# A change to a kernel

A Trainium2 kernel in raw Bass. Each change is traced through the code before it is run; then its result is given, and at the end why.

## The inputs

From the reference program:

~~~python
kernel_name = 'mk_conv_preact_d4_conv_nhwc256_0eda12'
~~~

The reference program's inputs, by name, type and shape:

~~~text
x: float32 [8, 32, 32, 256]
L0_conv_Wq: float32 [256, 256]
L0_conv_Wk: float32 [256, 256]
L0_conv_Wv: float32 [256, 256]
L0_conv_Wo: float32 [256, 256]
L0_conv_ln_g: float32 [32]
L0_conv_ln_b: float32 [32]
L1_conv_W_up: float32 [1024, 256]
L1_conv_conv_w: float32 [512, 1, 4]
L1_conv_conv_b: float32 [512]
L1_conv_Wq: float32 [128, 4, 4]
L1_conv_Wk: float32 [128, 4, 4]
L1_conv_Wv: float32 [128, 4, 4]
L1_conv_W_i: float32 [8, 1536]
L1_conv_b_i: float32 [8]
L1_conv_W_f: float32 [8, 1536]
L1_conv_b_f: float32 [8]
L1_conv_norm_w: float32 [512]
L1_conv_skip: float32 [512]
L1_conv_W_down: float32 [256, 512]
L2_conv_qkv_w: float32 [768, 256]
L2_conv_qkv_b: float32 [768]
L2_conv_proj_w: float32 [256, 256]
L2_conv_proj_b: float32 [256]
L2_conv_rpb: float32 [8, 13, 13]
L3_conv_w_qkv: float32 [768, 256]
L3_conv_w_qn: float32 [32]
L3_conv_w_kn: float32 [32]
L3_conv_w_wp: float32 [16, 256]
L3_conv_b_wp: float32 [16]
L3_conv_w_on: float32 [256]
L3_conv_w_out: float32 [256, 256]
~~~

## The kernel

This version passes the check below. Parts that the changes do not touch are left out, as marked.

~~~python
import concourse.bass as bass
from concourse import mybir
from contextlib import ExitStack
import numpy as np
F32 = mybir.dt.float32
BF16 = mybir.dt.bfloat16
ALU = mybir.AluOpType
ACT = mybir.ActivationFunctionType
AX = mybir.AxisListType
B, SIDE, C = 8, 32, 256
T = SIDE * SIDE
P = 128
NT = T // P
HALVES = C // P
ROWS = P // SIDE
NH = 8
HD = C // NH
BANK = 512
# ... lines 19 to 22 left out
WIN = 7
NEG = -1.0e30
MASKW = (2 * (NT - 1) * ROWS + ROWS) * SIDE
class Layer:
    def __init__(self, nc, ctx, tag):
        self.nc, self.ctx, self.tag, self.sems = nc, ctx, tag, []
        self.ps = ctx.enter_context(nc.psum_tensor(tag + "_psum", [P, 8 * BANK], F32))
    def sb(self, name, shape, dt=F32):
        return self.ctx.enter_context(self.nc.sbuf_tensor(self.tag + "_" + name, shape, dt))
    def sem(self, name):
        s = self.ctx.enter_context(self.nc.semaphore(self.tag + "_" + name))
        self.sems.append(s)
        return s
# ... lines 36 to 43 left out
        self.sem, self.n = sem, 0
# ... lines 45 to 50 left out
def shape_constants():
# ... lines 52 to 56 left out
    half = 1.0 / 10000.0 ** np.linspace(0.0, 1.0, HD // 2)
    angle = np.repeat(half, 2).astype(f)
    sign = np.where(part % 2 == 0, -1.0, 1.0)[:, None]
    turn = np.tile(angle, P // HD)[:, None] * np.arange(2 * SIDE - 1, dtype=f)[None, :]
    c["rot_table"] = np.concatenate([np.cos(turn), np.sin(turn) * sign], 1).astype(f)
    decay = np.log(1.0 - 2.0 ** (-2.0 - 5.0 * np.arange(NH) / NH))
    rel = np.arange(MASKW // SIDE) - (NT - 1) * ROWS
# ... lines 64 to 66 left out
    by_col = HD ** -0.5 / np.sqrt(line)
    c["decay"] = (np.exp(d[:, None] * decay[None, :, None, None]) * by_col[None, :, None, :]).reshape(P, NH * MASKW).astype(f)
    by_row = np.repeat(1.0 / np.sqrt(line), HD, 0).reshape(HALVES, P, SIDE)
    c["row_scale"] = by_row.transpose(1, 0, 2).reshape(P, HALVES * SIDE).astype(f)
    c["group_mean"] = np.kron(np.eye(P // 8), np.full((8, 8), 1.0 / 8.0)).astype(f)
    c["head_mean"] = np.kron(np.eye(P // HD), np.full((HD, HD), 1.0 / HD)).astype(f)
# ... lines 73 to 83 left out
    c["strip_pick"] = np.kron(np.eye(IT), np.ones((32, 1))).astype(f)
# ... lines 85 to 117 left out
def groupnorm(nc, L, g, x_in, xn, bank, b, load=None):
    with nc.Block() as block:
# ... lines 120 to 124 left out
        def _(dve):
# ... lines 126 to 135 left out
            nc.vector.tensor_tensor(g.mv[:, :, 1], g.mv[:, :, 1], g.sq[:, :], ALU.add).then_inc(g.chan, 1)
# ... lines 137 to 141 left out
            nc.vector.tensor_scalar(g.sq[:, :], g.sq[:, :], 0.0, 1e-5, ALU.max, ALU.add).then_inc(g.var, 1)
# ... lines 143 to 146 left out
            for hf in range(HALVES):
                i = nc.vector.tensor_scalar(xn[:, hf, :], x_in[:, hf, :], g.rstd[:, hf:hf + 1],
                                            g.shift[:, hf:hf + 1], ALU.mult, ALU.add)
# ... lines 150 to 156 left out
        def _(act):
            act.wait_ge(g.var, 1)
            nc.scalar.activation(g.root[:, :], g.sq[:, :], ACT.Sqrt).then_inc(g.sd, 1)
class Norm:
    def __init__(self, L, v):
# ... lines 162 to 173 left out
        self.var = L.sem("gn_variance")
# ... lines 175 to 189 left out
class Split:
    Q = ((0, 1, 2), (0, 0, 1))
    K = ((0, 0, 0), (1, 2, 1))
    ROWS = 3 * HD
    SLOTS = 4
    def __init__(self, L, parts=None):
# ... lines 196 to 221 left out
    def sync(self, nc, sp, scores_ready):
        for h in range(NH):
            sp.wait_ge(self.part_ready, 6 * (h // 4 + 1))
            if h >= self.SLOTS:
                sp.wait_ge(scores_ready, NT * (h - self.SLOTS + 1))
            r = (h % 4) * HD
            for side, stack, which in ((0, self.q, self.Q), (1, self.k, self.K)):
                for m in range(2):
                    for j, part in enumerate(which[m]):
                        sp.dma_start(stack[j * HD:(j + 1) * HD, h % self.SLOTS, m, :],
                                     self.parts[part][r:r + HD, side * HALVES + h // 4, :]
# ... lines 233 to 254 left out
    def region(self, name):
        c0 = self.first + self.where(name)[0] * self.width
        return self.ps[:, c0:c0 + self.width]
# ... lines 258 to 271 left out
class Groups:
    def __init__(self, L, xT):
# ... lines 274 to 280 left out
        self.var = L.sb("gn_var", [P, HALVES])
# ... lines 282 to 298 left out
    def combine(self, nc, dve, step):
# ... lines 300 to 305 left out
        nc.vector.tensor_tensor(self.mv[:, :, 1], self.mv[:, :, 1], self.sqm[:, :], ALU.add).then_inc(self.got_moments, 1)
# ... lines 307 to 312 left out
    def collect(self, nc, dve, ring, b):
# ... lines 314 to 316 left out
        nc.vector.tensor_scalar(self.negm[:, :], src[:, :, 0], -1.0, 0.0, ALU.mult,
                                ALU.add).then_inc(ring.took(("gn", b)), 1)
    def variance(self, nc, pool, step, ring, b):
        ring.is_taken(pool, ("gn", b))
        step(pool, nc.gpsimd.tensor_tensor(self.var[:, :], self.gm[:, :, 0], self.gm[:, :, 0], ALU.mult))
        step(pool, nc.gpsimd.tensor_tensor(self.var[:, :], self.gm[:, :, 1], self.var[:, :], ALU.subtract))
        nc.gpsimd.tensor_scalar(self.var[:, :], self.var[:, :], 0.0, 1e-5, ALU.max, ALU.add).then_inc(self.got_var, 1)
    def root(self, nc, act, b):
        act.wait_ge(self.got_var, b + 1)
        nc.scalar.activation(self.rstd[:, :], self.var[:, :], ACT.Ln).then_inc(self.got_log, 1)
        act.wait_ge(self.got_log, b + 1)
        nc.scalar.activation(self.rstd[:, :], self.rstd[:, :], ACT.Exp, scale=-0.5).then_inc(self.got_root, 1)
    def apply(self, nc, pool, xn, b, hf, s=slice(0, T)):
        return nc.gpsimd.tensor_scalar(xn[:, hf, s], self.x(b)[:, hf, s], self.negm[:, hf:hf + 1], self.rstd[:, hf:hf + 1],
                                       ALU.add, ALU.mult)
TILE = 4
KEYS = TILE + WIN - 1
NKEY = KEYS * KEYS
BANDS = SIDE // TILE
STEP = 4
STEPS = T // TILE ** 2 // STEP
QUADS = 2 * NT
HALF_BATCHES = HALVES * B
def layer0_fill(H, n):
    b, g = H // HALVES, H % HALVES
    if n == 9 and g == 0 and b + 1 < B:
# ... lines 343 to 350 stand in the diff
    for H in range(HALF_BATCHES):
        for n in range(QUADS):
            order += [("s", H * QUADS + n, 0), ("s", H * QUADS + n, 1)] + layer0_fill(H, n)
    return order + [("var", HALF_BATCHES - 1), ("out", B - 1, 0), ("out", B - 1, 1)]
def layer0(nc, A, x, y, added):
    with ExitStack() as ctx:
        L = Layer(nc, ctx, "l0")
        PS = L.ps
        ring = Ring(L, layer0_order(), 3, 0, T)
        vstep, pstep = Chain(L.sem("vstep")), Chain(L.sem("pstep"))
        wq = L.sb("wq", [P, HALVES, C])
        wk = L.sb("wk", [P, HALVES, C])
        wv = L.sb("wv", [P, HALVES, C])
        wo = L.sb("wo", [P, HALVES, C])
        table = L.sb("rot_table", [P, 2 * (2 * SIDE - 1)])
        row_scale = L.sb("row_scale", [P, HALVES, SIDE])
        decay = L.sb("decay", [P, NH, MASKW])
        head_mean = L.sb("head_mean", [P, P])
        ln_g = L.sb("ln_g", [P, 1])
        ln_b = L.sb("ln_b", [P, 1])
        ones = L.sb("ones", [P, HD])
        wmean = L.sb("wv_mean", [P, HALVES, NH])
        xT = [L.sb(f"xT{s}", [P, HALVES, T]) for s in range(2)]
# ... lines 374 to 383 stand in the diff
        square = L.sb("square", [P, T])
# ... lines 385 to 391 stand in the diff
        res_loaded, stored = L.sem("res_loaded"), L.sem("stored")
        def wview(w):
            return w.rearrange("(k p) n -> p k n", p=P)
        load_all(nc, L, [
            (wq[:, :, :], wview(A["L0_WqT"])), (wk[:, :, :], wview(A["L0_WkT"])),
            (wv[:, :, :], wview(A["L0_WvT"])), (wo[:, :, :], wview(A["L0_WoT"])),
            (norm.group_mean[:, :], A["group_mean"]), (head_mean[:, :], A["head_mean"]),
            (table[:, :], A["rot_table"]), (row_scale[:, :, :].rearrange("p g r -> p (g r)"), A["row_scale"]),
            (ln_g[:, :], A["L0_ln_g"]), (ln_b[:, :], A["L0_ln_b"]),
        ])
        with nc.Block() as block:
            @block.vector
            def _(dve):
                nc.vector.memset(ones[:, :], 1.0)
                heads = wv[:, :, :].rearrange("p k (h d) -> p k h d", d=HD)
                vstep(dve, nc.vector.tensor_reduce(wmean[:, :, :], heads, axis=AX.X, op=ALU.add))
                vstep(dve, nc.vector.tensor_scalar(wmean[:, :, :], wmean[:, :, :], 1.0 / HD, 0.0, ALU.mult, ALU.add))
                vstep(dve, nc.vector.tensor_tensor(heads, heads, wmean[:, :, :].unsqueeze(3).to_broadcast([P, HALVES, NH, HD]),
                                                   ALU.subtract))
        L.barrier_and_clear()
        vstep.restart()
        def by_row(ap):
            return ap.rearrange("p (r c) -> p r c", c=SIDE)
        def turned(k, a):
            t = table[:, k * (2 * SIDE - 1) + a * SIDE // 2:(k + 1) * (2 * SIDE - 1)]
            return bass.AP(t.tensor, t.offset, [t.ap[0], [1, SIDE // 2], [1, SIDE]])
        HALVED = ("q", "k", "var", "out")
        halved_before = {}
        for name in layer0_order():
            if name[0] in HALVED:
                halved_before[name] = len(halved_before)
# ... lines 423 to 435 stand in the diff
                def load(b):
                    sp.dma_start(norm.x(b)[:, :, :], x[b, :, :, :]).then_inc(norm.loaded[b % 2], 16)
                load(0)
                for g in range(HALVES):
                    sp.dma_start(decay[:, 4 * g:4 * g + 4, :].rearrange("p h n -> p (h n)"),
                                 A["decay"][:, 4 * g * MASKW:4 * (g + 1) * MASKW]).then_inc(decay_loaded[g], 16)
                load(1)
                for b in range(B + 1):
                    if b > 0 and b + 1 < B:
                        ring.is_full(sp, ("v", 2 * b - 1))
                        load(b + 1)
                    for m in range(HALVES if b > 0 else 0):
# ... lines 448 to 455 left out
            def _(pe):
                def fill(name):
# ... lines 458 to 470 left out
                    elif kind == "v":
                        ring.may_fill(pe, name)
                        for t in range(NT):
                            i = project_tokens(nc, out[:, t * P:(t + 1) * P], xT[b % 2], wv[:, :, g * P:(g + 1) * P], t)
                    elif kind == "var":
# ... lines 476 to 493 left out
                def scores(H, n):
                    N, g, m, J = quad(H, n)
                    if n == 0:
                        pe.wait_ge(rot_done, 2 * (H + 1))
                    for p in range(2):
# ... lines 499 to 501 left out
                        for a in range(2):
                            r = (2 * p + a) * HD
                            i = nc.tensor.matmul(out[:, a * BANK:(a + 1) * BANK], qk[r:r + HD, g, 1, J * P:(J + 1) * P],
                                                 qk[r:r + HD, g, 0, m * BANK:(m + 1) * BANK], start=True, stop=True)
                        i.then_inc(ring.filled(name), 1)
                def weigh(N):
                    H, n = N // QUADS, N % QUADS
                    N, g, m, J = quad(H, n)
                    if n == 0:
                        ring.is_taken(pe, ("v", H))
                    if J == 0 and N > 0:
                        pe.wait_ge(o_copied, N // NT)
                    for p in range(2):
                        ring.is_taken(pe, ("s", N, p))
                    for a in range(4):
                        h = 4 * g + a
# ... lines 518 to 530 stand in the diff
                for H in range(HALF_BATCHES):
# ... lines 532 to 547 stand in the diff
            @block.vector
            def _(dve):
                def half_full(name, a):
                    if a == 0:
                        dve.wait_ge(half_filled, halved_before[name] + 1)
                    else:
                        ring.is_full(dve, name)
# ... lines 555 to 566 stand in the diff
                def variance(H):
                    name, g = ("var", H), H % HALVES
                    dve.wait_ge(den_ready, 2 * (H + 1))
                    for a in range(2):
                        half_full(name, a)
                        s = slice(a * BANK, (a + 1) * BANK)
                        i = nc.vector.scalar_tensor_tensor(D[:, g, s], D[:, g, s], 1e-5, ring.region(name)[:, s], ALU.mult, ALU.add)
                    i.then_inc(ring.took(name), 1)
                def normalise(H):
                    g = H % HALVES
                    dve.wait_ge(inv_ready, H + 1)
                    nc.vector.tensor_tensor(O[:, g, :], O[:, g, :], D[:, g, :], ALU.mult).then_inc(y_ready, 1)
                def residual(b, m):
                    name = ("out", b, m)
                    dve.wait_ge(res_loaded, 16 * (HALVES * b + m + 1))
                    for a in range(2):
                        half_full(name, a)
                        s = slice(a * BANK, (a + 1) * BANK)
                        i = nc.vector.tensor_tensor(res[:, s], res[:, s], ring.region(name)[:, s], ALU.add)
                    i.then_inc(ring.took(name), 1)
                def weight(H, n):
                    N, g, m, J = quad(H, n)
                    s0 = (NT - 1 - J) * ROWS * SIDE + m * BANK
                    if N >= 2:
                        dve.wait_ge(weighed, N - 1)
                        dve.wait_ge(sized, N - 1)
# ... lines 593 to 602 left out
                rotate(("q", 0))
                rotate(("k", 0))
                for H in range(HALF_BATCHES):
                    b, g = H // HALVES, H % HALVES
                    for n in range(QUADS):
                        weight(H, n)
                        for name in layer0_fill(H, n):
                            if name[0] in ("q", "k"):
                                rotate(name)
                            elif name[0] == "var":
                                variance(H - 1)
                            elif name[0] == "gn":
                                norm.collect(nc, dve, ring, b + 1)
                            elif name[0] == "out":
# ... lines 617 to 623 stand in the diff
                for m in range(HALVES):
                    residual(B - 1, m)
            @block.scalar
            def _(act):
                LN_SET = "natural_log_exp_and_others"
                def values(H):
                    name, g = ("v", H), H % HALVES
                    ring.is_full(act, name)
                    nc.scalar.activation(V[:, :, g * P:(g + 1) * P], ring.region(name).rearrange("p (t c) -> p t c", c=P),
                                         ACT.Copy).then_inc(ring.took(name), 1)
# ... lines 634 to 641 stand in the diff
                        ring.is_taken(act, ("s", N, q))
                    nc.scalar.activation(sizes[:, slot(N), :, :], probs[:, N % 2, :, :], ACT.Abs).then_inc(sized, 1)
                def copy_output(k):
                    g, s = halved(k)
                    act.wait_ge(weighed, (k + 1) * NT)
                    if k % 4 == 2 and k > 4:
                        ring.is_full(act, ("out", k // 4 - 1, 1))
# ... lines 649 to 655 stand in the diff
                    if H > 0:
                        ring.is_full(act, ("var", H - 1))
                    nc.scalar.activation(square[:, :], O[:, H % HALVES, :], ACT.Square).then_inc(squared, 1)
                def inverse(H):
                    g = H % HALVES
                    if g == 1 or H // HALVES + 1 == B:
                        nc.scalar.preload_act_table_set(LN_SET)
                    ring.is_taken(act, ("var", H))
                    nc.scalar.activation(D[:, g, :], D[:, g, :], ACT.Ln).then_inc(log_ready, 1)
                    act.wait_ge(log_ready, H + 1)
                    nc.scalar.activation(D[:, g, :], D[:, g, :], ACT.Exp, scale=-0.5).then_inc(inv_ready, 1)
                def gelu(H):
                    act.wait_ge(y_ready, H + 1)
                    if H % HALVES == 0 and H > 0:
                        ring.is_full(act, ("out", H // HALVES - 1, 1))
                    to = O[:, 1, :] if H % HALVES else g0[:, :]
                    nc.scalar.activation(to, O[:, H % HALVES, :], ACT.Gelu, bias=ln_b[:, :], scale=ln_g[:, :]).then_inc(g_ready, 1)
                nc.scalar.preload_act_table_set(LN_SET)
                norm.root(nc, act, 0)
                values(0)
                for H in range(HALF_BATCHES):
                    b, g = H // HALVES, H % HALVES
                    for n in range(QUADS):
                        if n == 0 and H > 0:
                            copy_output(2 * H - 1)
                        if n == NT:
                            copy_output(2 * H)
                        if n == 5 and H > 0:
                            copy_sums(2 * H - 1)
                        if n == 13:
                            copy_sums(2 * H)
# ... lines 687 to 697 stand in the diff
                            norm.root(nc, act, b + 1)
                copy_output(2 * HALF_BATCHES - 1)
                squares(HALF_BATCHES - 1)
                copy_sums(2 * HALF_BATCHES - 1)
                inverse(HALF_BATCHES - 1)
                gelu(HALF_BATCHES - 1)
# ... lines 704 to 710 stand in the diff
                def rotate(name):
                    H = name[1]
                    U, g = 2 * H + (name[0] == "k"), H % HALVES
# ... lines 714 to 724 stand in the diff
                                                    ALU.mult)
                    i.then_inc(rot_done, 1)
                def denominator(k):
                    g, s = halved(k)
                    pool.wait_ge(d_copied, k + 1)
                    pstep(pool, nc.gpsimd.tensor_scalar(D[:, g, s], D[:, g, s], 50000.0, 1.0, ALU.min, ALU.max))
                    nc.gpsimd.tensor_tensor(D[:, g, s], D[:, g, s], D[:, g, s], ALU.mult).then_inc(den_ready, 1)
                def add_pair(p):
# ... lines 733 to 738 stand in the diff
                for H in range(HALF_BATCHES):
                    b, g = H // HALVES, H % HALVES
                    for n in range(QUADS):
                        if n == 5 and H > 0:
# ... lines 743 to 754 stand in the diff
CHUNKS = BANK // P
LAST = UNITS * CHUNKS
D2 = DH + 2
ROOT_EPS = 1e-5 ** 0.5
def layer1_fill(u, t):
    p, n, f = u + 2, u + 1, u - 1
    names = {0: [("z", f, 0), ("z", f, 1), ("g", n)], 1: [("fi", n), ("q", n, 0), ("q", n, 1)], 2: [("r", f, 0), ("r", f, 1), ("tok", n)],
             3: [("up", p, 0), ("up", p, 1), ("down", f)]}[t]
    names = [name for name in names if 0 <= name[1] < UNITS]
    if t == 0 and u % 2 == 0 and u // 2 + 1 < B:
        names.append(("gn", u // 2 + 1))
    return names
# ... lines 767 to 771 left out
        N = u * CHUNKS + t
# ... lines 773 to 778 left out
def layer1(nc, A, x, y, rows_c, rows_e):
    with ExitStack() as ctx:
        L = Layer(nc, ctx, "l1")
        PS = L.ps
        ring = Ring(L, layer1_order(), 3, 0, T)
        vstep, astep, pstep = Chain(L.sem("vstep")), Chain(L.sem("astep")), Chain(L.sem("pstep"))
# ... lines 785 to 804 left out
        ones = L.sb("ones", [P, BANK])
# ... lines 806 to 810 left out
        O = [L.sb(f"O{s}", [P, IT, BANK]) for s in range(2)]
# ... lines 812 to 833 left out
        NV = CHUNKS * 2 * NH
        vals = L.sb("tok_vals", [P, 2, NV + IT * CHUNKS])
        norm = Groups(L, xT)
# ... lines 837 to 854 left out
        def first(N):
            return N % NT == 0
        def last(N):
            return N % NT == NT - 1
        def links(N):
            return N - N // NT
# ... lines 861 to 863 left out
        def e_loads(N):
            return N // 2 + 1 if N % 2 else N // 2 - N // NT
        def by_pair(ap):
            return ap.rearrange("p (a b) n -> p b a n", b=2)
        with nc.Block() as block:
            @block.sync
            def _(sp):
# ... lines 871 to 885 left out
                def store_row(row, to, done, n):
                    for r in range(2):
                        sp.dma_start(to[n % 2].rearrange("(i r) n -> r i n", r=2)[r], row[r::32, :]).then_inc(done, 16)
# ... lines 889 to 943 left out
            def _(pe):
# ... lines 945 to 951 left out
                def fill(name):
# ... lines 953 to 981 left out
                    elif kind == "tok":
# ... lines 983 to 988 left out
                        nc.tensor.matmul(out[:, 0:NV].rearrange("p (t s h) -> p t s h", s=2, h=NH)[:, :, 1, :], ones[:, 0:P],
# ... lines 990 to 1023 left out
                def tokens(N):
# ... lines 1025 to 1027 left out
                    if not last(N):
# ... lines 1029 to 1034 left out
                def weigh(N):
# ... lines 1036 to 1039 left out
                    out = PS[:, (6 + N % 2) * BANK:(7 + N % 2) * BANK]
# ... lines 1041 to 1052 left out
                def sums(N):
# ... lines 1054 to 1057 left out
                    if N < LAST:
# ... lines 1059 to 1066 left out
                        if not last(N):
# ... lines 1068 to 1077 left out
                def fold():
                    G = 2 * NH
                    pe.wait_ge(rest_loaded, 272)
                    for i in range(IT):
                        c0 = 6 * BANK + i * G
                        nc.tensor.matmul(PS[:, c0:c0 + G], back[:, 0, i, :], gw[:, 0, i, :], start=True, stop=False)
                        nc.tensor.matmul(PS[:, c0:c0 + G], back[:, 1, i, :], gw[:, 1, i, :], start=False, stop=True)
                    for i in range(IT):
                        c0 = 6 * BANK + (IT + i) * G
                        nc.tensor.matmul(PS[:, c0:c0 + G], back[:, 2, i, :], gw[:, 2, i, :], start=True, stop=True)
                    for i in range(IT):
                        m = nc.tensor.matmul(PS[:, 7 * BANK + i * P:7 * BANK + (i + 1) * P], back[:, 0, i, :], back[:, 1, i, :],
# ... lines 1090 to 1109 left out
            def _(dve):
# ... lines 1111 to 1118 left out
                def tokens(N):
# ... lines 1120 to 1122 left out
                    if not last(N):
# ... lines 1124 to 1134 left out
                def convolve(n, p, steps):
# ... lines 1136 to 1138 left out
                    for j in range(1, TAPS):
                        for a in range(2):
# ... lines 1141 to 1144 left out
                            m = nc.vector.scalar_tensor_tensor(acc, xm[n % 2][:, i, TAPS - 1 - j:TAPS - 1 - j + BANK],
                                                               conv_w[:, i, TAPS - 1 - j:TAPS - j], acc, ALU.mult, ALU.add)
# ... lines 1147 to 1152 left out
                def rows(n):
# ... lines 1154 to 1163 left out
                    vstep(dve, nc.vector.tensor_tensor_scan(lc[:, :], ones[:, :], R0[:, :], carry[:, 0:1] if n % 2 else 0.0,
                                                            ALU.mult, ALU.add))
# ... lines 1166 to 1174 left out
                def sums(N):
# ... lines 1176 to 1178 left out
                    if N < LAST:
                        if not last(N):
                            U = out[:, 0:IT * D2].rearrange("p (i d) -> p i d", d=D2)
                            if first(N):
                                nc.vector.tensor_copy(state[:, :, :], U).then_inc(state_ready, 1)
                            else:
# ... lines 1185 to 1187 left out
                                nc.vector.tensor_tensor(state[:, :, :], faded[:, :, :], U, ALU.add).then_inc(state_ready, 1)
# ... lines 1189 to 1201 left out
                def variance(f):
                    ring.is_taken(dve, ("ud", 4 * (f + 1)))
                    dve.wait_ge(n_ready, f + 1)
                    nc.vector.scalar_tensor_tensor(VR[f % 2][:, :], NR[f % 2][:, :], 1.0e36, VR[f % 2][:, :], ALU.min,
                                                   ALU.add).then_inc(var_ready, 1)
# ... lines 1207 to 1213 left out
                def skip(f):
                    for i in range(IT):
                        ring.is_taken(dve, ("r", f, i // 2))
                        o = O[f % 2][:, i, :]
                        nc.vector.scalar_tensor_tensor(o, xa[f % 3][:, i, :], cols[:, 1, i:i + 1], o, ALU.mult,
                                                       ALU.add).then_inc(skipped, 1)
# ... lines 1220 to 1226 left out
                def residual(f):
# ... lines 1228 to 1230 left out
                    nc.vector.tensor_tensor(res[f % 2][:, :, :], res[f % 2][:, :, :],
                                            ring.region(name).rearrange("p (m n) -> p m n", m=HALVES), ALU.add).then_inc(ring.took(name), 1)
                def constants():
                    G = 2 * NH
                    nc.vector.memset(eps[:, :], ROOT_EPS * 1e-6)
                    nc.vector.memset(ones[:, :], 1.0)
# ... lines 1237 to 1244 left out
                    vstep(dve, nc.vector.tensor_reduce(wmean[:, :, :], heads, axis=AX.X, op=ALU.add))
                    vstep(dve, nc.vector.tensor_scalar(wmean[:, :, :], wmean[:, :, :], 1.0 / DH, 0.0, ALU.mult, ALU.add))
                    nc.vector.tensor_tensor(heads, heads, wmean[:, :, :].unsqueeze(3).to_broadcast([P, IT, 2, DH]), ALU.subtract)
                    dve.wait_ge(folded, 1)
                    nc.vector.tensor_copy(wg[:, :, 0:G], PS[:, 6 * BANK:6 * BANK + 2 * IT * G].rearrange(
# ... lines 1250 to 1252 left out
                for u, t in layer1_steps():
# ... lines 1254 to 1279 left out
                    if t == 0 and 0 <= f < UNITS:
                        variance(f)
            @block.scalar
            def _(act):
# ... lines 1284 to 1293 left out
                def token_values(n):
# ... lines 1295 to 1300 left out
                    to = vals[:, n % 2, 0:NV].rearrange("p (t s h) -> p t s h", s=2, h=NH)
                    nc.scalar.activation(to[:, :, 0, :], src[:, :, 0, :], ACT.Copy)
                    nc.scalar.activation(to[:, :, 1, :], src[:, :, 1, :], ACT.Exp)
# ... lines 1304 to 1363 left out
                def copy_out(N):
# ... lines 1365 to 1368 left out
                    bank = PS[:, (6 + N % 2) * BANK:(7 + N % 2) * BANK].rearrange("p (i n) -> p i n", n=P)
# ... lines 1370 to 1381 left out
                for u, t in layer1_steps():
# ... lines 1383 to 1410 left out
                    if t == 1 and u % 2 == 0 and u // 2 + 1 < B:
                        norm.root(nc, act, u // 2 + 1)
                        if u == -2:
                            act.wait_ge(folded, 1)
                            nc.scalar.activation(wq[:, :, :].rearrange("p i n -> p (i n)"), PS[:, 7 * BANK:8 * BANK], ACT.Copy,
# ... lines 1416 to 1418 left out
            def _(pool):
# ... lines 1420 to 1423 left out
                def row_args(n):
# ... lines 1425 to 1432 left out
                    pstep(pool, nc.gpsimd.tensor_tensor(fd[:, :], e0, e1, ALU.subtract))
# ... lines 1434 to 1438 left out
                    nc.gpsimd.tensor_tensor(R1[s][:, :], R1[s][:, :], R3[:, :], ALU.add).then_inc(args_ready, 1)
# ... lines 1440 to 1448 left out
                for u, t in layer1_steps():
# ... lines 1450 to 1455 left out
                    if t == 0 and b is not None:
                        norm.variance(nc, pool, pstep, ring, b)
# ... lines 1458 to 1472 left out
class Tiles:
    def __init__(self, L, keys, side, vimg, slots):
# ... lines 1475 to 1486 left out
        self.turned, self.pt_ready, self.weighed = L.sem("turned"), L.sem("pt_ready"), L.sem("weighed")
# ... lines 1488 to 1495 left out
    def scores(self, nc, pe, N, add=None):
# ... lines 1497 to 1500 left out
        if add is not None:
            for g in range(HALVES):
                nc.tensor.matmul(self.ps[64 * g:64 * g + 64, c0:c0 + STEP * NKEY], add[0], add[1], start=True, stop=False)
        for i in range(STEP):
            _, tr, tc = self.tile(N, i)
            r0, k0 = self.start_row(tr), self.start_row(tc)
            for g in range(HALVES):
                image = self.keys[b % 2][:, g, :].rearrange("p (r c) -> p r c", c=self.side)
                m = nc.tensor.matmul(self.ps[64 * g:64 * g + 64, c0 + i * NKEY:c0 + (i + 1) * NKEY],
                                     self.q[:, g, tr * BANDS + tc, :], image[:, r0:r0 + KEYS, k0:k0 + KEYS],
                                     start=add is None, stop=add is None or i == STEP - 1)
        m.then_inc(self.s_ready, 1)
    def turn(self, nc, pe, N):
# ... lines 1514 to 1519 left out
        m.then_inc(self.turned, 1)
    def weigh(self, nc, pe, N):
# ... lines 1522 to 1525 left out
        for i in range(STEP):
            _, tr, tc = self.tile(N, i)
            for g in range(HALVES):
                for a in range(4):
                    h = 4 * g + a
                    out = self.ps[a * HD:(a + 1) * HD, (4 + g) * BANK:(5 + g) * BANK].rearrange("p (r c) -> p r c", c=SIDE)
                    r0 = tr % 4 * TILE
                    m = nc.tensor.matmul(out[:, r0:r0 + TILE, tc * TILE:(tc + 1) * TILE],
                                         self.v[0:NKEY, N % self.slots, i, h * HD:(h + 1) * HD],
                                         self.pt[0:NKEY, N % 2, i * P + h * 16:i * P + (h + 1) * 16], start=True, stop=True)
        m.then_inc(self.weighed, 1)
    def add_and_low(self, nc, dve, N, adds, gain):
        dve.wait_ge(self.s_ready, N + 1)
        if N >= 4:
            dve.wait_ge(self.turned, N - 3)
        for i in range(STEP):
            c0 = N % 2 * BANK + i * NKEY
            nc.vector.tensor_tensor_reduce(out=self.logits[:, N % 4, i, :], in0=self.ps[:, c0:c0 + NKEY], in1=adds(N, i),
                                           scale=-gain, scalar=3.0e38, op0=ALU.add, op1=ALU.min,
# ... lines 1545 to 1548 left out
    def copy_turned(self, nc, dve, N):
        dve.wait_ge(self.turned, N + 1)
        if N >= 2:
            dve.wait_ge(self.weighed, N - 1)
# ... lines 1553 to 1565 left out
    def gather(self, sp, N):
        if N >= self.slots:
            sp.wait_ge(self.weighed, N - self.slots + 1)
# ... lines 1569 to 1596 left out
def layer2(nc, A, x, y, vimg):
    with ExitStack() as ctx:
        L = Layer(nc, ctx, "l2")
        PS = L.ps
        ring = Ring(L, layer2_order(), 2, 6 * BANK, BANK)
        vstep, pstep = Chain(L.sem("vstep")), Chain(L.sem("pstep"))
# ... lines 1603 to 1611 left out
        vs = L.sb("V", [P, NT, C])
        OT = L.sb("OT", [P, HALVES, T])
        norm = Groups(L, xT)
# ... lines 1615 to 1618 left out
        with nc.Block() as block:
# ... lines 1620 to 1731 left out
            def _(dve):
                def to_image(b, u):
# ... lines 1734 to 1736 left out
                    nc.vector.tensor_scalar(keys[b % 2][:, g, half * BANK:(half + 1) * BANK], ring.region(name),
                                            qkv_b[:, HALVES + g:HALVES + g + 1], None, ALU.add).then_inc(ring.took(name), 1)
                def residual(b, half, m):
# ... lines 1740 to 1742 left out
                    nc.vector.scalar_tensor_tensor(norm.x(b)[:, m, s], ring.region(name), proj_b[:, m:m + 1],
                                                   norm.x(b)[:, m, s], ALU.add, ALU.add).then_inc(ring.took(name), 1)
# ... lines 1745 to 1750 left out
                nc.vector.tensor_scalar(qkv_b[:, 0:HALVES], qkv_b[:, 0:HALVES], HD ** -0.5, None, ALU.mult).then_inc(bias_ready, 1)
                vstep(dve, nc.vector.tensor_tensor(bias[:, :, :], bias[:, :, :], window[:, :, :], ALU.add))
# ... lines 1753 to 1775 left out
            def _(act):
                def to_blocks(b, half, g):
                    name = ("q", b, half, g)
                    ring.is_full(act, name)
                    for a in range(4):
                        r = slice(a * HD, (a + 1) * HD)
                        to = w.q[r, g, half * 32:(half + 1) * 32, a * 16:(a + 1) * 16]
                        i = nc.scalar.activation(to, ring.region(name)[r, :].rearrange("p (t q) -> p t q", q=16), ACT.Identity,
                                                 bias=qkv_b[r, g:g + 1], scale=HD ** -0.5)
# ... lines 1785 to 1792 left out
                def copy_out(H):
                    b, half = H // 2, H % 2
                    act.wait_ge(w.weighed, STEPS // 2 * (H + 1))
                    if b > 0:
                        ring.is_full(act, ("out", b - 1, half, 1))
                    for g in range(HALVES):
                        nc.scalar.activation(OT[:, g, half * BANK:(half + 1) * BANK], PS[:, (4 + g) * BANK:(5 + g) * BANK],
# ... lines 1800 to 1830 left out
            def _(pool):
# ... lines 1832 to 1835 left out
                norm.variance(nc, pool, pstep, ring, 0)
# ... lines 1837 to 1839 left out
                for N in range(B * STEPS + 1):
# ... lines 1841 to 1843 left out
                    if b + 1 < B:
                        if n == 1:
                            norm.variance(nc, pool, pstep, ring, b + 1)
# ... lines 1847 to 1858 left out
def layer3_units(n):
# ... lines 1860 to 1862 left out
    return plan.get(n, [])
# ... lines 1864 to 1873 left out
def layer3_order():
    order = [("gn", 0)] + [unit_name(u, -1) for n in range(4, 11) for u in layer3_units(n) if u[0] != "out"]
    order += [("mean", 0, j) for j in range(8)]
    for b in range(B + 1):
        for n in range(STEPS):
            if b < B:
                order += {0: [("vT", b, 0, 0)], 1: [("vT", b, 0, 1), ("vT", b, 1, 0)], 2: [("vT", b, 1, 1)]}.get(n, [])
# ... lines 1881 to 1883 left out
            if b + 1 < B:
                order += [("mean", b + 1, j) for j in range(*MEANS_AT.get(n, (0, 0)))]
# ... lines 1886 to 1890 left out
def layer3(nc, A, x, out, vimg):
    with ExitStack() as ctx:
        L = Layer(nc, ctx, "l3")
        PS = L.ps
        order = layer3_order()
        ring = Ring(L, order, 2, 6 * BANK, BANK)
        silu_at = {name: n for n, name in enumerate(name for name in order if name[0] in ("v", "k", "q", "out"))}
        silu_names = list(silu_at)
        vstep, astep, pstep = Chain(L.sem("vstep")), Chain(L.sem("astep")), Chain(L.sem("pstep"))
# ... lines 1900 to 1918 left out
        vs = L.sb("V", [P, NT, C])
# ... lines 1920 to 1928 left out
        norm = Groups(L, xT)
# ... lines 1930 to 1942 left out
        with nc.Block() as block:
# ... lines 1944 to 2003 left out
            def _(pe):
# ... lines 2005 to 2078 left out
                for N in range(B * STEPS + 10):
# ... lines 2080 to 2102 left out
                    if b + 1 < B:
                        for j in range(*MEANS_AT.get(n, (0, 0))):
# ... lines 2105 to 2110 left out
            def _(dve):
                def silu(name):
                    kind, b = name[0], name[1]
                    if kind == "wp":
# ... lines 2115 to 2118 left out
                        nc.vector.tensor_scalar(wp_in[:, half, :], ring.region(name)[:, 0:P], b_wp[:, 0:1], None,
                                                ALU.add).then_inc(ring.took(name), 1)
# ... lines 2121 to 2124 left out
                    if kind == "v":
                        if b > 0:
                            dve.wait_ge(w.v_stored, 128 * b)
                        to = vs[:, 2 * name[2]:2 * name[2] + 2, :].rearrange("p t c -> p (t c)")
                    elif kind == "k":
# ... lines 2130 to 2132 left out
                        to = image[:, r0:r0 + 16, WIN // 2:WIN // 2 + SIDE]
                    elif kind == "q":
                        if b > 0:
                            dve.wait_ge(q_done, 4 * (b - 1) + 2 * name[2] + name[3] + 1)
                        to = sq_q[:, 2 * name[2] + name[3], :]
                    else:
                        if 4 * b + 2 * name[2] + name[3] >= 2:
                            dve.wait_ge(added, 4 * b + 2 * name[2] + name[3] - 1)
                        to = osq[:, name[3], :]
# ... lines 2142 to 2145 left out
                    nc.vector.scalar_tensor_tensor(to, t, 1.0, src, ALU.add, ALU.mult).then_inc(ring.took(name), 1)
                    if kind == "out":
# ... lines 2148 to 2150 left out
                        nc.vector.scalar_tensor_tensor(norm.x(b)[:, m, s], osq[:, m, :], 0.5, norm.x(b)[:, m, s], ALU.mult,
                                                       ALU.add).then_inc(added, 1)
                def wp_silu(b, half):
                    dve.wait_ge(wp_tanh, 2 * b + half + 1)
                    nc.vector.scalar_tensor_tensor(wp_in[:, half, :], rec[:, half, 0:P], 1.0, wp_in[:, half, :], ALU.add,
# ... lines 2156 to 2163 left out
                def finish(b, half, g):
# ... lines 2165 to 2170 left out
                    nc.vector.tensor_tensor(OT[:, g, s], OT[:, g, s], VT[:, H % 3, g, :], ALU.add).then_inc(z_ready, 1)
                def scale_query(b, j):
# ... lines 2173 to 2177 left out
                    for a in range(4):
                        r = slice(a * HD, (a + 1) * HD)
# ... lines 2180 to 2195 left out
                nc.vector.scalar_tensor_tensor(w_qk[:, 0:1], w_qk[:, 0:1], HD ** -0.5 / GAIN, w_qk[:, 1:2], ALU.mult,
# ... lines 2197 to 2212 left out
                for N in range(B * STEPS + 10):
# ... lines 2214 to 2233 left out
                    if b + 1 < B:
                        if n in (13, 14):
                            scale_query(b + 1, n - 13)
                        for u in range(*KEYS_AT.get(n, (0, 0))):
# ... lines 2238 to 2246 left out
            def _(act):
# ... lines 2248 to 2270 left out
                def squares(b, j):
# ... lines 2272 to 2277 left out
                    to = square[:, j % 3, :]
                    if MEANS[j][0] == "k":
# ... lines 2280 to 2282 left out
                        nc.scalar.activation(to.rearrange("p (r c) -> p r c", c=SIDE), k, ACT.Square).then_inc(sq_ready, 1)
                    else:
                        nc.scalar.activation(to, sq_q[:, number_of(j), :], ACT.Square).then_inc(sq_ready, 1)
# ... lines 2286 to 2307 left out
                def copy_out(b, half):
                    H = 2 * b + half
                    act.wait_ge(w.weighed, STEPS // 2 * (H + 1))
# ... lines 2311 to 2315 left out
                    for g in range(HALVES):
                        bank = PS[:, (4 + g) * BANK:(5 + g) * BANK]
# ... lines 2318 to 2359 left out
                for N in range(B * STEPS + 10):
# ... lines 2361 to 2388 left out
                    if b < B:
                        for k in range(*SOFT_PLAN.get(n, (0, 0))):
# ... lines 2391 to 2395 left out
                    if b + 1 < B:
                        for j in range(*SQUARES_AT.get(n, (0, 0))):
                            squares(b + 1, j)
                    if b + 1 < B:
                        for j in range(*ROOTS_AT.get(n, (0, 0))):
                            root_of_mean(b + 1, j)
            @block.gpsimd
            def _(pool):
                def affine(b):
                    s = b % 2
                    pool.wait_ge(wp_loaded, 256 * (b + 1))
                    pstep(pool, nc.gpsimd.tensor_scalar(sharp[:, s, :], args[:, 1, :], -9.5 / 4, -(9.5 / 2 + 0.5) / 2, ALU.mult, ALU.add))
                    pstep(pool, nc.gpsimd.tensor_scalar(width[:, :], args[:, 0, :], -MAXD / 2, -(MAXD / 2 + 0.5), ALU.mult, ALU.add))
# ... lines 2409 to 2411 left out
                def soft_args(M):
                    if M >= SOFTS:
                        pool.wait_ge(w.l_ready, STEP * (M - SOFTS + 1))
                    for i in range(STEP):
                        b, tr, tc = w.tile(M, i)
                        t = tr * BANDS + tc
                        m = nc.gpsimd.tensor_scalar(soft[:, M % SOFTS, i * NKEY:(i + 1) * NKEY], dist[:, :],
                                                    sharp[:, b % 2, t:t + 1], border[:, b % 2, t:t + 1], ALU.mult, ALU.add)
# ... lines 2420 to 2429 left out
                norm.variance(nc, pool, pstep, ring, 0)
# ... lines 2431 to 2435 left out
                for N in range(B * STEPS + 1):
# ... lines 2437 to 2439 left out
                    if b < B:
                        for k in range(*SOFT_PLAN.get(n, (0, 0))):
                            if b * STEPS + k < B * STEPS:
                                soft_args(b * STEPS + k)
                    if b + 1 < B and n == 2:
                        norm.variance(nc, pool, pstep, ring, b + 1)
# ... lines 2446 to 2462 left out
def kernel(**inputs):
# ... lines 2464 to 2472 left out
    for n in ("ln_g", "ln_b"):
        arrays[f"L0_{n}"] = _np.tile(i[f"L0_conv_{n}"], P // HD)[:, None]
# ... lines 2475 to 2507 left out
    arrays["L3_w_qk"] = _np.stack([_np.tile(i["L3_conv_w_qn"], P // HD), _np.tile(i["L3_conv_w_kn"], P // HD)], 1)
# ... lines 2509 to 2514 left out
~~~

## The check

Each version is built for the chip and then run in the instruction-level simulator with its race detector on. The run must end, and the outputs must be finite and agree with the reference within bounds. A version can fail by a data race, a semaphore race, a deadlock, NaN or inf, wrong values, a read of memory that it has not written, or a refusal by the build. The simulator fills memory that was never written with NaN and refuses most reads of bytes that still belong to an earlier tile. The race detector takes semaphore waits and drains, with what follows from them, as order. Queue order serves between TensorE's matmuls and transposes, except in the row-tile case below; on another engine it does not order a compute instruction's write after an earlier compute instruction's read, whatever the distance. It also counts as data races, when nothing orders them, two engines on one PSUM bank and 32-partition quadrant, reads included; two matmuls from different row tiles of one tiling mode into one bank and quadrant; and two Pool instructions in which different Q7 cores both read or both write the same 16 partitions, the cores being counted from each operand's start partition. A wait on an engine's compute instruction covers its earlier compute instructions. Most reads of SBUF or PSUM bytes last written under another tensor's name are refused, padding included.

## Change 1, to the kernel above

~~~diff
--- before.py
+++ after.py
@@ -343,8 +343,7 @@
         return [("gn", b + 1)]
     if n == (1 if g else 13) and b > 0:
         return [("out", b - 1, g)]
-    late = 2 * g
-    names = {1 + late: [("q", H + 1)], 3 + late: [("k", H + 1)], 5 + late: [("var", H - 1)], 7 + late: [("v", H + 1)]}.get(n, [])
+    names = {3: [("q", H + 1)], 5: [("var", H - 1)], 7: [("k", H + 1)], 11: [("v", H + 1)]}.get(n, [])
     return [name for name in names if 0 <= name[1] < HALF_BATCHES]
 def layer0_order():
     order = [("gn", 0), ("q", 0), ("k", 0), ("v", 0)]
@@ -374,10 +373,10 @@
         norm = Groups(L, xT)
         res = L.sb("res", [P, T])
         qk = L.sb("qk", [P, HALVES, 2, T])
-        sw = L.sb("swapped", [P, 2, T])
+        sw = L.sb("swapped", [P, T])
         V = L.sb("V", [P, NT, C])
         probs = L.sb("probs", [P, 2, 4, BANK])
-        sizes = L.sb("sizes", [P, 5, 4, BANK])
+        sizes = L.sb("sizes", [P, 6, 4, BANK])
         O = L.sb("O", [P, HALVES, T])
         D = L.sb("D", [P, HALVES, T])
         g0 = L.sb("gelu0", [P, T])
@@ -385,7 +384,7 @@
         half_filled = L.sem("half_filled")
         decay_loaded = [L.sem(f"decay_loaded{s}") for s in range(HALVES)]
         xn_ready, sw_ready, rot_done = L.sem("xn_ready"), L.sem("sw_ready"), L.sem("rot_done")
-        sized, weighed, summed = L.sem("sized"), L.sem("weighed"), L.sem("summed")
+        sized, weighed, joined, summed = L.sem("sized"), L.sem("weighed"), L.sem("joined"), L.sem("summed")
         o_copied, d_copied, den_ready = L.sem("o_copied"), L.sem("d_copied"), L.sem("den_ready")
         squared, log_ready, inv_ready, y_ready, g_ready = (L.sem(n) for n in (
             "squared", "log_ready", "inv_ready", "y_ready", "g_ready"))
@@ -423,13 +422,12 @@
         def quad(H, n):
             return H * QUADS + n, H % HALVES, n // NT, n % NT
         def slot(N):
-            return N // 2 % 3 if N % 2 == 0 else 3 + N // 2 % 2
+            return N // 2 % 4 if N % 2 == 0 else 4 + N // 2 % 2
         def pair_added(eng, p):
             eng.wait_ge(added[p % 3], 16 * (p // 3 + 1))
         def halved(k):
             return k // 2 % HALVES, slice(k % 2 * BANK, (k % 2 + 1) * BANK)
-        PAIRS = NT // 2
-        LATE = 3
+        FOURS = NT // 4
         with nc.Block() as block:
             @block.sync
             def _(sp):
@@ -518,13 +516,13 @@
                         i = nc.tensor.matmul(PS[a * HD:(a + 1) * HD, 6 * BANK:7 * BANK], V[:, J, h * HD:(h + 1) * HD],
                                              probs[:, N % 2, a, :], start=(J == 0), stop=(J == NT - 1))
                     i.then_inc(weighed, 1)
-                def add_sizes(p):
-                    pair_added(pe, p)
-                    if p % PAIRS == 0 and p > 0:
-                        pe.wait_ge(d_copied, p // PAIRS)
+                def add_sizes(f):
+                    pe.wait_ge(joined, f + 1)
+                    if f % FOURS == 0 and f > 0:
+                        pe.wait_ge(d_copied, f // FOURS)
                     for a in range(4):
-                        i = nc.tensor.matmul(PS[a * HD:(a + 1) * HD, 7 * BANK:8 * BANK], ones[:, :], sizes[:, slot(2 * p), a, :],
-                                             start=(p % PAIRS == 0), stop=(p % PAIRS == PAIRS - 1))
+                        i = nc.tensor.matmul(PS[a * HD:(a + 1) * HD, 7 * BANK:8 * BANK], ones[:, :], sizes[:, slot(4 * f + 2), a, :],
+                                             start=(f % FOURS == 0), stop=(f % FOURS == FOURS - 1))
                     i.then_inc(summed, 1)
                 for name in layer0_order()[0:4]:
                     fill(name)
@@ -532,16 +530,16 @@
                     for n in range(QUADS):
                         N = H * QUADS + n
                         scores(H, n)
-                        if n % 2 == 0 and N // 2 >= LATE:
-                            add_sizes(N // 2 - LATE)
+                        if n % 4 == 0 and N >= 8:
+                            add_sizes(N // 4 - 2)
                         for name in layer0_fill(H, n):
                             fill(name)
                         if N > 0:
                             weigh(N - 1)
                 last = HALF_BATCHES * QUADS
                 weigh(last - 1)
-                for p in range(last // 2 - LATE, last // 2):
-                    add_sizes(p)
+                for f in range(last // 4 - 2, last // 4):
+                    add_sizes(f)
                 fill(("var", HALF_BATCHES - 1))
                 for m in range(HALVES):
                     fill(("out", B - 1, m))
@@ -555,12 +553,12 @@
                 def rotate(name):
                     H = name[1]
                     U = 2 * H + (name[0] == "k")
-                    if U >= 2:
-                        dve.wait_ge(rot_done, U - 1)
+                    if U >= 1:
+                        dve.wait_ge(rot_done, U)
                     for a in range(2):
                         half_full(name, a)
                         s = slice(a * BANK, (a + 1) * BANK)
-                        nc.vector.stream_shuffle(sw[:, U % 2, s], ring.region(name)[:, s], [p ^ 1 for p in range(32)]).then_inc(sw_ready, 1)
+                        nc.vector.stream_shuffle(sw[:, s], ring.region(name)[:, s], [p ^ 1 for p in range(32)]).then_inc(sw_ready, 1)
                         i = nc.vector.tensor_tensor(by_row(qk[:, H % HALVES, U % 2, s]), by_row(ring.region(name)[:, s]),
                                                     turned(0, a), ALU.mult)
                     i.then_inc(ring.took(name), 1)
@@ -617,7 +615,7 @@
                                 residual(*name[1:])
                         if g == 0 and b + 1 < B and n == 6:
                             norm.moments(nc, dve, vstep, b + 1)
-                        if H > 0 and n == 7 + 2 * g:
+                        if H > 0 and n == 7:
                             normalise(H - 1)
                 variance(HALF_BATCHES - 1)
                 normalise(HALF_BATCHES - 1)
@@ -634,8 +632,8 @@
                 def size(H, n):
                     N, g, m, J = quad(H, n)
                     p = N // 2
-                    if N % 2 == 0 and p >= 3:
-                        act.wait_ge(summed, p - 2)
+                    if N % 2 == 0 and p >= 4:
+                        act.wait_ge(summed if p % 2 else joined, (p - 4) // 2 + 1)
                     if N % 2 == 1 and p >= 2:
                         pair_added(act, p - 2)
                     for q in range(2):
@@ -649,7 +647,7 @@
                     nc.scalar.activation(O[:, g, s], PS[:, 6 * BANK:7 * BANK], ACT.Copy).then_inc(o_copied, 1)
                 def copy_sums(k):
                     g, s = halved(k)
-                    act.wait_ge(summed, (k + 1) * PAIRS)
+                    act.wait_ge(summed, (k + 1) * FOURS)
                     nc.scalar.activation(D[:, g, s], PS[:, 7 * BANK:8 * BANK], ACT.Copy).then_inc(d_copied, 1)
                 def squares(H):
                     act.wait_ge(o_copied, 2 * (H + 1))
@@ -687,11 +685,11 @@
                         size(H, n)
                         if n == 0 and H > 0:
                             squares(H - 1)
-                        if n == 6 + 2 * g and H > 0:
+                        if n == 6 and H > 0:
                             inverse(H - 1)
-                        if n == 7 + 2 * g and H + 1 < HALF_BATCHES:
+                        if n == 11 and H + 1 < HALF_BATCHES:
                             values(H + 1)
-                        if n == 8 + 2 * g and H > 0:
+                        if n == 8 and H > 0:
                             gelu(H - 1)
                         if g == 0 and n == 10 and b + 1 < B:
                             nc.scalar.preload_act_table_set(LN_SET)
@@ -704,7 +702,6 @@
             @block.gpsimd
             def _(pool):
                 def apply(b):
-                    norm.variance(nc, pool, pstep, ring, b)
                     pool.wait_ge(norm.got_root, b + 1)
                     for hf in range(HALVES):
                         norm.apply(nc, pool, norm.x(b), b, hf).then_inc(xn_ready, 1)
@@ -714,11 +711,11 @@
                     for a in range(2):
                         pool.wait_ge(sw_ready, 2 * U + a + 1)
                         s = slice(a * BANK, (a + 1) * BANK)
-                        i = nc.gpsimd.tensor_tensor(by_row(sw[:, U % 2, s]), by_row(sw[:, U % 2, s]), turned(1, a), ALU.mult)
+                        i = nc.gpsimd.tensor_tensor(by_row(sw[:, s]), by_row(sw[:, s]), turned(1, a), ALU.mult)
                     pstep(pool, i)
                     ring.is_taken(pool, name)
                     to = qk[:, g, U % 2, :]
-                    i = nc.gpsimd.tensor_tensor(to, to, sw[:, U % 2, :], ALU.add)
+                    i = nc.gpsimd.tensor_tensor(to, to, sw[:, :], ALU.add)
                     if name[0] == "q":
                         pstep(pool, i)
                         i = nc.gpsimd.tensor_tensor(by_row(to), by_row(to), row_scale[:, g, :].unsqueeze(2).to_broadcast([P, SIDE, SIDE]),
@@ -733,6 +730,12 @@
                     pool.wait_ge(sized, 2 * p + 2)
                     nc.gpsimd.dma_start(sizes[:, slot(2 * p), :, :], sizes[:, slot(2 * p + 1), :, :],
                                         accum_op=ALU.add).then_inc(added[p % 3], 16)
+                def join_pairs(f):
+                    for p in (2 * f, 2 * f + 1):
+                        pair_added(pool, p)
+                    nc.gpsimd.tensor_tensor(sizes[:, slot(4 * f + 2), :, :], sizes[:, slot(4 * f + 2), :, :], sizes[:, slot(4 * f), :, :],
+                                            ALU.add).then_inc(joined, 1)
+                norm.variance(nc, pool, pstep, ring, 0)
                 apply(0)
                 rotate(("q", 0))
                 rotate(("k", 0))
@@ -743,12 +746,18 @@
                             denominator(2 * H - 1)
                         if n == 13:
                             denominator(2 * H)
+                        p = H * QUADS // 2 + n // 2
                         if n % 2:
-                            add_pair(H * QUADS // 2 + n // 2)
-                        if n - 2 * g in (1, 3) and H + 1 < HALF_BATCHES:
-                            rotate(("q" if n - 2 * g == 1 else "k", H + 1))
+                            add_pair(p)
+                            if p % 2 == 0 and p > 0:
+                                join_pairs(p // 2 - 1)
+                        if n in (3, 7) and H + 1 < HALF_BATCHES:
+                            rotate(("q" if n == 3 else "k", H + 1))
                         if g == 0 and b + 1 < B and n == 9:
+                            norm.variance(nc, pool, pstep, ring, b + 1)
+                        if g == 0 and b + 1 < B and n == 11:
                             apply(b + 1)
+                join_pairs(HALF_BATCHES * QUADS // 4 - 1)
                 denominator(2 * HALF_BATCHES - 1)
         L.barrier_and_clear()
 UNITS = 2 * B
~~~

### Trace

**Step 1. The diff by hunk.**
- `layer0_fill`: for both `g`, `q` moves to n=3, `var` to 5, `k` to 7, `v` to 11.
- Buffers: `sw` becomes [P, T] (single). `sizes` grows from 5 to 6 slots.
- New semaphore `joined`.
- `slot`: even N uses `N//2 % 4`, odd N uses `4 + N//2 % 2`. `FOURS = 2` replaces `PAIRS`, `LATE`.
- PE `add_sizes(f)`: one four per call, bank 7, issued at n%4==0, plus two at the end.
- DVE `rotate` waits `rot_done >= U`; `normalise` is at n=7.
- ACT `size` waits `joined` or `summed`; `copy_sums` counts fours; inverse, values and gelu are at n=6, 11, 8.
- Pool: `norm.variance` leaves `apply`; `apply(b+1)` is at n=11; `join_pairs` is new; rotations are at n=3 and 7.

**Step 2. Does SBUF still fit?** Bytes per partition, in order:
- The four weights give 8192, table 504, row_scale 256, decay 8·1920·4 = 61440: 70392.
- head_mean 512, ln 8, ones 128, wmean 64: 71104.
- xT 16384, res 4096, qk 16384, sw 4096: 112064.
- V 8192, probs 16384, sizes 6·8192 = 49152: 185792.
- O 8192, D 8192, g0 4096, square 4096: 210368.
- `group_mean` adds 512: 210880.

By the Trainium skill's SBUF page, about 208 KiB = 212992 bytes are usable on trn2. That leaves 2112 bytes for the other `Groups` tensors. The one printed is `var`, a [P, 2]-sized array; its other allocations are left out. Net growth is 4096 bytes. The sum fits on printed evidence, with a thin margin.

**Step 3. Slots of `sizes`.** Pair p uses even slot p%4 and odd slot 4+p%2. `join_pairs(0)` adds slot(0)=0 into slot(2)=1, and PE reads slot 1. `join_pairs(1)` adds slot 2 into 3. `join_pairs(2)` is back at 0 into 1.

Can ACT overwrite a slot too early? The wait is `summed if p % 2 else joined, (p - 4) // 2 + 1`.
- p=4 writes slot 0 and needs joined ≥ 1, which is join 0, its last reader.
- p=5 writes slot 1 and needs summed ≥ 1, which is PE's f=0.
- p=127 needs summed ≥ 62. Pair 123 belongs to f=61, so the count matches.

Odd slots keep `pair_added(act, p - 2)`, which fits two slots.

**Step 4. DMA completion and the three `added` semaphores.** Pool issues `add_pair(p)`, then for even p joins pairs p−2 and p−1 after `pair_added(pool, p)` for both. Could a different DMA's increments meet those waits? Pair p+1 shares pair p−2's semaphore, but Pool issues it later. Pair p uses the third one. For pair p+3, `sized` ≥ 2p+8 implies ACT already waited for pair p. So each semaphore has one DMA in flight, as the skill's DMA page asks (one semaphore per in-flight slot).

The join's inputs are thus landed. Its operands are all SBUF fp32, [P,4,512], starting at partition 0, so the Q7 cores keep to their own partitions. Its output is the same access pattern as `in0`. `then_inc(joined, 1)` fires on completion.

**Step 5. PE counts.** N=8 gives f=0, N=12 gives f=1, N=252 gives f=61; the tail `range(62, 64)` gives 62 and 63. Pool's loop joins f=0..62 (p=2..126), and `join_pairs(63)` follows it. A half has 8 tiles, so two fours: start on even f, stop on odd. `copy_sums(k)` waits summed ≥ 2(k+1), and f=2k+2 waits d_copied ≥ k+1. Bank 7 is protected both ways.

**Step 6. Do these waits form a cycle?** Take H in the middle.
- Pool n=1 (p=8H) issues join 4H−1.
- PE at N=16H+4 does `add_sizes(4H-1)`, giving summed 4H.
- ACT n=5 `copy_sums(2H-1)` needs summed 4H. Pool n=5 `denominator(2H-1)` needs that copy. DVE n=5 `variance(H-1)` needs den_ready 2H.
- ACT's earlier sizes: n=2 needs summed 4H−1 (PE N=16H); n=4 needs joined 4H (Pool n=1). Both are earlier.
- n=6 needs summed 4H; n=8 joined 4H+1 (Pool n=5); n=10 summed 4H+1 (PE n=8, d_copied 2H met); n=12 joined 4H+2 (Pool n=9); n=14 summed 4H+2 (PE n=12).
- ACT n=13 `copy_sums(2H)` needs summed 4H+2, also PE n=12. Pool's n=13 denominator comes after its n=9 join.

At the end, f=62 needs d_copied 31 from ACT n=13 of H=15, and f=63 needs only the final join. Every wait points backward.

**Step 7. The single `sw`.** DVE rotation U waits `rot_done, U`; Pool raises it on the last instruction of each rotation, after reading all of `sw`. U=1 waits for 1. In a middle H, q (U=2H+2) needs 2H+2, met earlier, and k at n=7 needs 2H+3, from Pool's n=3 rotation. Pool's n=3 work needs sized 16H+4 and DVE's own n=3 shuffle, neither behind DVE n=7. `pstep(pool, i)` separates Pool's in-place product from the final add. `scores(H+1, 0)` needs rot_done 2(H+2), reached at Pool n=7.

`qk` for H+1 overwrites what PE read in H−1; the filled semaphore of the later projection covers those matmuls.

**Step 8. Ring and moved fills.** Fills at 3, 5, 7, 9, 11, 13 and 1 do not collide; `gn` returns alone at n=9. The q entry's slot was s(2,1), freed by `weight(2)`. s(5,0) reuses q's slot, taken after `weight(3)`. s(13,0) reuses v's, taken by ACT after `size(11)`. DVE consumes in the same `layer0_fill` order, so `halved_before` agrees. V's old half was last read by `weigh(16H-1)`, ahead of the v fill at n=11 whose completion `values` awaits.

The var chain: `inverse` at 6 follows `variance` at 5, `normalise` at 7, `gelu` at 8; each waits on the previous.

**Step 9. Split groupnorm.** Pool n=9 does `variance` after DVE's `collect`; ACT `root` at n=10 waits got_var; Pool `apply` at n=11 waits got_root. Batch 0 calls `variance` explicitly before `apply(0)`. `var` is rewritten only after Pool waited for the previous root. `load(b+1)` waits for `v` 2b−1, still the last projection of that buffer. q of the next batch is filled at n=3 of odd H, after `apply`. The LN table is still preloaded before root, and after gelu at n=8.

**Step 10. Weighing.** No race, cycle or miscount was found. The riskiest new access is ACT rewriting a joined slot, closed by `act.wait_ge(summed if p % 2 else joined, (p - 4) // 2 + 1)`. The residual doubt is the roughly 2 KiB SBUF margin beside unprinted `Groups` lines. The forecast is a pass.

Verdict before the run: it passes the check (chance of passing: 85 in 100).

### Result

The version passed the check. It also gave the right result on a Trainium2 chip.

## Why change 1 passed

A near version deadlocked:

~~~text
DeadlockException: Deadlock detected!
simulate(): machine quiescent with 23 timeline(s) still parked — deadlock:
  Core 0: ACT waits for PL, PL waits for ACT.
  Core 0: ACT is stuck at I-6458 (Activation, kernel.py:326): l0_gn_var_ready (Sem115) is 1 and must be >= 2. PL I-7859 (TensorScalarPtr, kernel.py:323) would add 1, but comes 3 instructions after I-7853, where PL is stuck; 6 more instructions would add to it.
  Core 0: PL is stuck at I-7853 (DMACopy, kernel.py:732): l0_sized (Sem124) is 11 and must be >= 12. ACT I-6464 (Activation, kernel.py:641) would add 1, but comes 3 instructions after I-6458, where ACT is stuck; 244 more instructions would add to it.
[cut]
~~~

From that version to this one:

~~~diff
--- before.py
+++ after.py
@@ -703,5 +703,4 @@
             def _(pool):
                 def apply(b):
-                    norm.variance(nc, pool, pstep, ring, b)
                     pool.wait_ge(norm.got_root, b + 1)
                     for hf in range(HALVES):
@@ -737,4 +736,5 @@
                     nc.gpsimd.tensor_tensor(sizes[:, slot(4 * f + 2), :, :], sizes[:, slot(4 * f + 2), :, :], sizes[:, slot(4 * f), :, :],
                                             ALU.add).then_inc(joined, 1)
+                norm.variance(nc, pool, pstep, ring, 0)
                 apply(0)
                 rotate(("q", 0))
@@ -754,4 +754,6 @@
                         if n in (3, 7) and H + 1 < HALF_BATCHES:
                             rotate(("q" if n == 3 else "k", H + 1))
+                        if g == 0 and b + 1 < B and n == 9:
+                            norm.variance(nc, pool, pstep, ring, b + 1)
                         if g == 0 and b + 1 < B and n == 11:
                             apply(b + 1)
~~~

The easiest break is the crossing of ACT and Pool at batch 1's groupnorm. ACT at n=10 runs `size(H, n)` and then `norm.root`, which waits `self.got_var`. Pool at n=9 and at n=11 first runs `add_pair(p)`, which waits `sized` for `2 * p + 2`. For H=0, n=11, that is p=5 and 12.

In the near version `norm.variance` stood inside `apply`, called at n=11 after `add_pair`. ACT had finished sizes 0 to 10, so `l0_sized` was 11 and it parked for `l0_gn_var_ready` 2. Pool parked for `l0_sized` 12, three instructions before the TensorScalarPtr that would raise the variance count. The message names both waits.

Here `norm.variance(nc, pool, pstep, ring, b + 1)` runs at n=9. The `add_pair` before it has p=4 and needs 10, which sizes 0 to 9 supply; `join_pairs(1)` needs only pairs 2 and 3. ACT's root at n=10 can then run, `size` 11 raises 12, and Pool's n=11 `add_pair` and `apply` follow. The kernel before the change called the whole of `apply` at n=9, which protected it in the same way.

The deciding rule comes from the code: each engine meets its own waits in program order, so the increment must precede any wait that depends on it. The message confirms this.

The trace in hindsight. Step 9 decided it: "Pool n=9 does `variance`" before "ACT `root` at n=10", with `apply` at n=11. It did not count `sized` there (10 at n=9, 12 at n=11), so the margin that the near version lost was left implicit, and step 10 ranked the joined slot as riskiest instead. Step 2 rested on unprinted `Groups` lines: 210880 bytes listed and 2112 left; the pass settles that doubt. Step 8 relied on ring code that is left out, though its slot numbers recount correctly.

To carry over. When a signalling step is moved on one engine past other waits, compare the semaphore count each wait needs with what the partner engine has raised at the point where it parks for that signal.
